# A change to a kernel

A Trainium2 kernel in Tile. Each change is traced through the code before it is run; then its result is given, and at the end why.

## The kernel

This version passes the check below. Parts that the changes do not touch are left out, as marked.

~~~python
import functools
import itertools
from contextlib import ExitStack
import concourse.bass as bass
import concourse.tile as tile
from concourse import mybir
from concourse._compat import with_exitstack
from concourse.expressions import smin
from concourse.masks import make_identity
F32 = mybir.dt.float32
I32 = mybir.dt.int32
U32 = mybir.dt.uint32
AF = mybir.ActivationFunctionType
ALU = mybir.AluOpType
AX = mybir.AxisListType
P = 128
GB = 4
BUFS = 2
PACE = dict(free=0.26, edges=0.225, one=0.288, fronts=0.255, sums=0.255)
SLOTS = 32
FIRST = 16
EXTRA = SLOTS - FIRST
QUAD = 4
ZERO = 1024
NG = EXTRA // QUAD
XT = 6
HOLD = 40
FAR = 6
AHEAD = 3
LEAD = 4
TOP = 16.0
def bcast_rows(a: bass.AP, n: int) -> bass.AP:
    return bass.AP(tensor=a.tensor, offset=a.offset, ap=[[0, P], [1, n]])
def after(tc, ins, others, kind, why):
    dep = mybir.DependencyInfo(kind, mybir.DependencyReason.DATA)
    for o in others:
        tc.add_manual_dep(ins.ins, o.ins.name, dep, reason=why)
class Scatters:
    def __init__(self, tc, key):
        self.tc, self.key, self.all, self.ended = tc, key, [], None
    def add(self, ins):
        tc = self.tc
        keep = [o.ins for o in self.all[:1]]
        tc.declare_no_dep(ins.ins, group=self.key, keep=keep, reason="distinct rows")
        tc.add_to_no_dep_group(self.key, ins.ins)
        if self.all:
            after(tc, ins, self.all[:1], mybir.DependencyClass.NoSync, "behind the first scatter")
        self.all.append(ins)
    def before(self, reader):
        after(self.tc, reader, self.all, mybir.DependencyClass.Sync, "reads what was scattered")
# ... lines 51 to 78 left out
):
    nc = tc.nc
    B, N, D = x.shape
    NT = N // P
    DH = D // P
    HN = 512
    NV = N // HN
    HT = HN // P
    QN = HN // 2
    const = ctx.enter_context(tc.tile_pool(name="const", bufs=1))
    dram = ctx.enter_context(tc.tile_pool(name="dram", bufs=1, space=bass.MemoryType.DRAM))
    small = ctx.enter_context(tc.tile_pool(name="small", bufs=4))
    psum = []
    def bank():
        return psum[-1].tile([P, HN], F32, tag="bank", name="bank")
    def psum_pool(stack, name, bufs):
        psum.append(stack.enter_context(tc.tile_pool(name=name, bufs=bufs, space=bass.MemoryType.PSUM)))
        return psum[-1]
    recent = []
    BACK = 24
    def paced(ins, back=6):
        if recent:
            after(tc, ins, [recent[max(0, len(recent) - back)]], mybir.DependencyClass.Sync, "keeps pace")
        return ins
    def product(*args, **kw):
        recent.append(nc.tensor.matmul(*args, **kw))
        del recent[:-BACK]
        return recent[-1]
    turn = [0]
    by_scalar = [True]
    def evacuate(dst, src):
        turn[0] += 1
        if turn[0] % 2 and not by_scalar[0]:
            nc.vector.tensor_copy(dst, src)
        else:
            nc.scalar.activation(dst, src, AF.Copy)
    adj_sb = const.tile([P, NT, N], F32, name="adj_sb")
    adj_v = adj.rearrange("(t p) v -> p t v", p=P)
    def load_wm(pool, queue):
        wm = pool.tile([P, DH, D], F32, name="wm")
        queue.dma_start(wm, g0_Wm.rearrange("(c p) k -> p c k", p=P))
        nc.vector.tensor_scalar(wm, wm, beta3, None, ALU.mult)
        return wm
    def load_w1(pool, queue):
        w = pool.tile([P, DH, 3, D], F32, name="w1")
        for s, a in enumerate((g0_W1[:D], g0_W1[D:], g0_Wa)):
            queue.dma_start(w[:, :, s, :], a.rearrange("(c p) k -> p c k", p=P))
        return w
    def with_beta2(w):
        return nc.vector.tensor_scalar(w[:, :, 2, :], w[:, :, 2, :], beta2, None, ALU.mult)
    ident = const.tile([P, P], F32, name="ident")
    make_identity(nc, ident)
    def column(a, name):
        t = const.tile([P, DH], F32, name=name)
        nc.gpsimd.dma_start(t, a.rearrange("(h p) -> p h", p=P))
        return t
    def everywhere(a, n, name):
        t = const.tile([P, n], F32, name=name)
        nc.gpsimd.dma_start(t, bcast_rows(a, n))
        return t
# ... lines 139 to 141 left out
    def transpose_weight(dst, src):
        ps = bank()
        for dh in range(DH):
            for eh in range(DH):
                at = (dh * DH + eh) * P
                nc.tensor.transpose(ps[:, at : at + P], src[:, eh, dh * P : (dh + 1) * P], ident)
        nc.scalar.activation(dst, ps.rearrange("p (h d) -> p h d", h=DH), AF.Copy)
    class Attention:
        def __init__(self, W1, W2, b2, bias2, name):
            self.W1 = W1
            self.w2 = column(W2, f"{name}_w2")
            self.b2 = everywhere(b2, 1, f"{name}_b2")
            self.bias2 = column(bias2, f"{name}_bias2c")
            self.wT = const.tile([P, DH, D + 1], F32, name=f"{name}_wT")
            self.name = name
        def prepare(self, nat, pool=None):
            transpose_weight(self.wT[:, :, :D], nat)
            ps = bank()
            for dh in range(DH):
                for oh in range(DH):
                    nc.tensor.matmul(
                        ps[:, dh : dh + 1], nat[:, oh, dh * P : (dh + 1) * P], self.w2[:, oh : oh + 1],
                        start=oh == 0, stop=oh == DH - 1,
                    )
            nc.vector.tensor_copy(self.wT[:, :, D], ps[:, :DH])
            if pool is None:
                return
            self.rows = pool.tile([P, DH, P], F32, name=f"{self.name}_rows")
            for dh in range(DH):
                nc.vector.tensor_copy(self.rows[:, dh, :], self.wT[:, dh, D : D + 1].to_broadcast([P, P]))
# ... lines 172 to 187 left out
    def load_naturals(stage):
        t = stage(3 * DH * D).rearrange("p (i c k) -> p i c k", i=3, c=DH)
        for i, a in enumerate((g1_W, gat2.W1, gat3.W1)):
            nc.sync.dma_start(t[:, i], a.rearrange("(c p) k -> p c k", p=P))
        return t
    def prepare(t, pool=None):
        transpose_weight(l1wT, t[:, 0])
        for i, gat in enumerate((gat2, gat3)):
            gat.prepare(t[:, 1 + i], pool)
    adjT_d = dram.tile([NT, P, N], F32, name="adjT_d")
    zb_d = dram.tile([B, P, DH * N], F32, name="zb_d")
    hw_d = dram.tile([B, P, NT * D], F32, name="hw_d")
    hT_d = dram.tile([GB, P, DH * N], F32, name="hT_d")
    NGR = B // GB
    u_d = [dram.tile([N, GB * D], F32, name=f"u{g}_d") for g in range(NGR)]
    v_d = [dram.tile([N, GB * D], F32, name=f"v{g}_d") for g in range(NGR)]
    DUMP = N * N
    SPARE = DUMP + XT * QUAD * P
    dense = [dram.tile([SPARE + N * SLOTS, GB], F32, name=f"dense{i}_d") for i in range(BUFS)]
    TABLE = NG * NT * P
    WORDS = 16
    extra_d = dram.tile([2 * TABLE, WORDS], F32, name="extra_d")
    y_d = dram.tile([N, 2 * D], F32, name="y_d")
    part_d = dram.tile([XT * P + P, 2 * D], F32, name="part_d")
    row_d = dram.tile([2, B, (NT + 1) * P], F32, name="row_d")
    slot_v = const.tile([P, NT, SLOTS], U32, name="slot_v")
    slot_a = const.tile([P, NT, SLOTS], F32, name="slot_a")
    slot_at = const.tile([P, NT, SLOTS], U32, name="slot_at")
    x_node = const.tile([P, XT, 1 + QUAD], U32, name="x_node")
    x_at = const.tile([P, XT, QUAD], U32, name="x_at")
    x_a = const.tile([P, XT, QUAD], F32, name="x_a")
    def zero_pieces(i):
        flat = dense[i][:DUMP].rearrange("(c p r) b -> c p (r b)", p=P, r=ZERO // GB)
        return [flat[c] for c in range(flat.shape[0])]
    def load_h(pool, b, pieces=1):
        h = pool.tile([P, NT, D], F32, tag="wide", name="h")
        n = NT // pieces
        for t in range(0, NT, n):
            nc.sync.dma_start(h[:, t : t + n, :], x[b, t * P : (t + n) * P].rearrange("(t p) d -> p t d", p=P))
        return h
    def node_pairs(t):
        return t.rearrange("p (h n) -> p h n", h=DH)
    def load_kept(pools, b):
        h = load_h(pools[0], b)
        hT = node_pairs(pools[0].tile([P, DH * N], F32, tag="wide", name="hT"))
        nc.sync.dma_start(hT.rearrange("p h n -> p (h n)"), hT_d[b])
        return h, hT
    def turned(pool, h):
        hT = node_pairs(pool.tile([P, DH * N], F32, tag="wide", name="hT"))
        for v in range(NV):
            for dh in range(DH):
                ps = bank()
                for c in range(HT):
                    t = v * HT + c
                    nc.tensor.transpose(ps[:, c * P : (c + 1) * P], h[:, t, dh * P : (dh + 1) * P], ident)
                evacuate(hT[:, dh, v * HN : (v + 1) * HN], ps)
        return hT
    def edge_sides(st_pool, b, w1, hT):
        g, bl = divmod(b, GB)
        for t0 in range(0, NT, 2):
            st = st_pool.tile([P, 2, 3, D], F32, tag="st", name="st")
            for c in range(2):
                t = t0 + c
                ps, ps2 = bank(), bank()
                for dh in range(DH):
                    product(
                        ps, hT[:, dh, t * P : (t + 1) * P], w1[:, dh, :2, :].rearrange("p s k -> p (s k)"),
                        start=dh == 0, stop=dh == DH - 1,
                    )
                for dh in range(DH):
                    product(
                        ps2[:, :D], hT[:, dh, t * P : (t + 1) * P], w1[:, dh, 2, :],
                        start=dh == 0, stop=dh == DH - 1,
                    )
                nc.scalar.activation(st[:, c, :2, :], ps.rearrange("p (s k) -> p s k", s=2), AF.Copy)
                nc.scalar.activation(st[:, c, 2, :], ps2[:, :D], AF.Copy)
                yield 2.6
            ts = slice(t0, t0 + 2)
            for side, d in ((0, u_d[g]), (1, v_d[g])):
                view = d.rearrange("(t p) (c k) -> p t c k", p=P, c=GB)
                nc.sync.dma_start(view[:, ts, bl, :], st[:, :, side, :])
            nc.sync.dma_start(hw_d[b].rearrange("p (t d) -> p t d", t=NT)[:, ts, :], st[:, :, 2, :])
    def messages(pools, h, hT):
        mT = node_pairs(pools[1].tile([P, DH * N], F32, tag="wide", name="mT"))
        for dh in range(DH):
            for v in range(NV):
                cols = slice(v * HN, (v + 1) * HN)
                ps = bank()
                for ut in range(NT):
                    product(
                        ps, h[:, ut, dh * P : (dh + 1) * P], adj_sb[:, ut, cols],
                        start=ut == 0, stop=ut == NT - 1,
                    )
                nc.vector.tensor_tensor(mT[:, dh, cols], ps, hT[:, dh, cols], ALU.mult)
                yield 6.9
        return mT
    def without_edges(pools, b, hT, mT, wm):
        zb = node_pairs(pools[1].tile([P, DH * N], F32, tag="wide", name="zb"))
        for v in range(NV):
            cols = slice(v * HN, (v + 1) * HN)
            for eh in range(DH):
                ps = bank()
                for dh in range(DH):
                    product(
                        ps, wm[:, dh, eh * P : (eh + 1) * P], mT[:, dh, cols], start=dh == 0, stop=dh == DH - 1,
                    )
                nc.vector.scalar_tensor_tensor(zb[:, eh, cols], hT[:, eh, cols], beta1, ps, ALU.mult, ALU.add)
            yield 3.4
        nc.sync.dma_start(zb_d[b], zb.rearrange("p h n -> p (h n)"))
    NF = NG * NT
    to_u = const.tile([P, NF], U32, name="to_u")
    with ExitStack() as stack:
        prep = stack.enter_context(tc.tile_pool(name="prep", bufs=4))
        prep1 = stack.enter_context(tc.tile_pool(name="prep1", bufs=1))
        early = stack.enter_context(tc.tile_pool(name="early", bufs=8))
        psum_pool(stack, "psum", 8)
        def first_group():
            for b in range(GB):
                hT = turned(early, hs[b])
                nc.sync.dma_start(hT_d[b], hT.rearrange("p h n -> p (h n)"))
                yield 2.4
                yield from edge_sides(prep, b, w1, hT)
        w1 = load_w1(prep1, nc.scalar)
# ... lines 311 to 316 left out
        zero = prep1.tile([P, ZERO], F32, name="zero")
        nc.gpsimd.memset(zero, 0.0)
        ones = prep1.tile([P, P], F32, name="ones")
        nc.gpsimd.memset(ones, 1.0)
        below = prep1.tile([P, P], F32, name="below")
# ... lines 322 to 324 left out
        spare_row = prep1.tile([P, NF], F32, name="spare_row")
# ... lines 326 to 328 left out
        empty = prep1.tile([P, XT, WORDS], F32, name="empty")
# ... lines 330 to 343 left out
        nb2 = const.tile([P, 1], F32, name="nb2")
        zbias = const.tile([P, DH], F32, name="zbias")
        l1wT = const.tile([P, DH, D], F32, name="l1wT")
# ... lines 347 to 349 left out
        def clear():
            if zeros:
                paced(nc.scalar.dma_start(zeros.pop(0), zero))
        def more(n):
            for _ in range(n):
                next(work, None)
        there = prep1.tile([P, NT], F32, name="there")
        for t in range(NT):
            more(4)
            row = adj_sb[:, t, :]
            left = prep.tile([P, N], F32, tag="left", name="left")
# ... lines 361 to 373 left out
        full = prep1.tile([P, NG, NT], F32, name="full")
# ... lines 375 to 382 left out
        held = prep1.tile([P, NT, SLOTS], F32, name="held")
        nc.vector.tensor_scalar(held, slot_a, 0.0, None, ALU.is_gt)
        counts = prep1.tile([P, 4], F32, name="counts")
# ... lines 386 to 388 left out
        twice = prep1.tile([P, NT, SLOTS - 1], F32, name="twice")
# ... lines 390 to 392 left out
        missed = prep1.tile([P, 1], F32, name="missed")
# ... lines 394 to 399 left out
        total = prep1.tile([P, NF], F32, name="total")
# ... lines 401 to 403 left out
        while step < NF:
            nxt = prep1.tile([P, NF], F32, name=f"run{step}")
# ... lines 406 to 409 left out
        fits = prep1.tile([P, 1], F32, name="fits")
        nc.vector.tensor_scalar(fits, run[:, NF - 1 : NF], float(XT * P), None, ALU.is_le)
        ok = const.tile([P, 1], I32, name="ok")
        nc.vector.scalar_tensor_tensor(ok, ps3[:, :1], 0.0, fits, ALU.is_equal, ALU.mult)
        to = prep1.tile([P, NF], F32, name="to")
# ... lines 415 to 426 left out
    def layers(pools, b, edge_sums, h, hT, w1, wm):
        wide, row, part = pools
        def wtile(name):
            return wide.tile([P, DH * N], F32, tag="wide", name=name)
        def feat_major(name):
            return wtile(name).rearrange("p (h n) -> p h n", h=DH)
        def node_major(name):
            return wtile(name).rearrange("p (t d) -> p t d", t=NT)
        mT = feat_major("mT")
# ... lines 436 to 475 left out
        for v in range(NV):
            cols = slice(v * HN, (v + 1) * HN)
            sums = [bank() for _ in range(DH)]
            for jt in range(NT):
                a = part.tile([P, HN], F32, tag="part", name="adjT_in")
# ... lines 481 to 491 left out
        def gat(xT, weights, name, emit):
            wT, rows, b2, bias2 = weights.wT, weights.rows, weights.b2, weights.bias2
            frow = row.tile([P, N], F32, tag="row", name="frow")
# ... lines 495 to 502 left out
            fcol = small.tile([P, NT], F32, name="fcol")
# ... lines 504 to 516 left out
            for v in range(NV):
                cols = slice(v * HN, (v + 1) * HN)
                eT = [wtile("eT").rearrange("p (t n) -> p t n", n=HN) for _ in range(2)]
                total = small.tile([P, HT], F32, name="total")
                for c in range(HT):
                    it = v * HT + c
                    t = row.tile([P, N], F32, tag="row", name="t")
                    nc.scalar.activation(t, frow, AF.Identity, bias=fcol[:, it : it + 1])
                    nc.vector.scalar_tensor_tensor(t, t, 0.01, t, ALU.mult, ALU.max)
                    low = small.tile([P, 1], F32, name="low")
# ... lines 527 to 540 left out
                share = small.tile([P, HT], F32, name="share")
# ... lines 542 to 547 left out
                shares = part.tile([P, HN], F32, tag="part", name="shares")
# ... lines 549 to 564 left out
        def store(v, o):
            back = wtile("back").rearrange("p (t d) -> p t d", d=D)
            for c in range(HT):
                it = v * HT + c
                ps = bank()
                for dh in range(DH):
                    nc.tensor.transpose(ps[:, dh * P : (dh + 1) * P], o[:, dh, it * P : (it + 1) * P], ident)
                evacuate(back[:, c, :], ps[:, :D])
            nc.sync.dma_start(
                out[b, v * HN : (v + 1) * HN].rearrange("(t p) d -> p t d", p=P), back[:, :HT, :]
            )
        yield from gat(x2T, gat3, "x3T", store)
    with tc.If(listed > 0) as arm:
        with ExitStack() as stack:
            zs = stack.enter_context(tc.tile_pool(name="zs", bufs=2, reuse_waits="tile"))
            slot_pool = stack.enter_context(tc.tile_pool(name="slots", bufs=LEAD + 2, reuse_waits="tile"))
            wide_z = stack.enter_context(tc.tile_pool(name="wide_z", bufs=4, reuse_waits="tile"))
            wide_t = stack.enter_context(tc.tile_pool(name="wide_t", bufs=5, reuse_waits="tile"))
            psum_pool(stack, "banks", 8)
            gd_pool = stack.enter_context(tc.tile_pool(name="gd", bufs=4, reuse_waits="tile"))
            gc_pool = stack.enter_context(tc.tile_pool(name="gc", bufs=2, reuse_waits="tile"))
            put = [Scatters(tc, f"scores {g}") for g in range(NGR)]
            finished = []
            TW = NT * (D + 1)
            def gather(dst, src, at, **how):
                return nc.gpsimd.indirect_dma_start(
                    out=dst, out_offset=None, in_=src[:], in_offset=bass.IndirectOffsetOnAxis(ap=at, axis=0), **how,
                )
            def scatter(dst, at, src):
                return nc.gpsimd.indirect_dma_start(
                    out=dst[:], out_offset=bass.IndirectOffsetOnAxis(ap=at, axis=0), in_=src, in_offset=None,
                )
            def score_steps(pool):
                W = GB * D
# ... lines 599 to 606 left out
                node = pool.tile([P, NT], F32, name="node")
# ... lines 608 to 610 left out
                spare = pool.tile([P, NT, SLOTS], F32, name="spare")
# ... lines 612 to 615 left out
                held = pool.tile([P, NT, SLOTS], F32, name="held")
                where = pool.tile([P, NT, SLOTS], F32, name="where")
                def search(part, t):
                    for lo in range(part.start, part.stop, 8):
                        sl = slice(lo, lo + 8)
                        nc.vector.max_index(slot_v[:, t, sl], slot_a[:, t, sl], adj_sb[:, t, :])
                def places(part):
                    n = part.stop - part.start
                    nc.vector.tensor_scalar(held[:, :, part], slot_a[:, :, part], 0.0, None, ALU.is_gt)
                    at = where[:, :, part]
                    nc.vector.scalar_tensor_tensor(
                        at, node.unsqueeze(2).to_broadcast([P, NT, n]), float(N), slot_v[:, :, part], ALU.mult, ALU.add
                    )
                    nc.vector.tensor_tensor(at, at, spare[:, :, part], ALU.subtract)
                    nc.vector.tensor_tensor(at, at, held[:, :, part], ALU.mult)
                    nc.vector.tensor_tensor(slot_at[:, :, part], at, spare[:, :, part], ALU.add)
                own, others = slice(0, FIRST), slice(FIRST, SLOTS)
                for t in range(NT):
                    search(own, t)
                    if t == 0:
                        sources(us, *tiles[0])
# ... lines 637 to 640 left out
                def to_extra_rows():
                    rows = pool.tile([P, NG, NT, WORDS], F32, name="xrows")
                    nc.gpsimd.memset(rows, 0.0)
                    for q in range(NG):
                        sl = slice(FIRST + QUAD * q, FIRST + QUAD * (q + 1))
                        nc.vector.tensor_copy(rows[:, q, :, 0], node)
                        nc.vector.tensor_copy(rows[:, q, :, 1 : 1 + QUAD], slot_v[:, :, sl])
                        nc.vector.tensor_copy(rows[:, q, :, 1 + QUAD : 1 + 2 * QUAD], slot_a[:, :, sl])
                        nc.vector.tensor_copy(rows[:, q, :, 1 + 2 * QUAD : 1 + 3 * QUAD], slot_at[:, :, sl])
                    moved = Scatters(tc, "extra rows")
                    for q in range(NG):
                        for t in range(NT):
                            k = q * NT + t
                            moving.append((moved, extra_d, to_u[:, k : k + 1], rows[:, q, t, :]))
                    return moved
                def from_extra_rows(moved):
                    got = pool.tile([P, XT, WORDS], F32, name="got")
                    moved.before(paced(nc.sync.dma_start(got, extra_d[: XT * P].rearrange("(i p) w -> p i w", p=P))))
                    return got
                def unpack(got):
                    paced(nc.vector.tensor_copy(x_node, got[:, :, : 1 + QUAD]))
                    nc.vector.tensor_copy(x_a, got[:, :, 1 + QUAD : 1 + 2 * QUAD])
                    nc.vector.tensor_copy(x_at, got[:, :, 1 + 2 * QUAD : 1 + 3 * QUAD])
                ending = []
                def done(group):
                    if ending and put[ending[0]] is group and all(w[0] is not group for w in waiting):
                        finished.append(ending.pop(0))
                moved, got, arrive = None, None, 0
                later = mybir.DependencyClass.NoSync
                for n, (g, t, k) in enumerate(todo):
                    if n + LEAD < len(todo):
                        last = fetch(us, zt, *todo[n + LEAD])
                    for _ in range(0 if n < HOLD else 2 if n % 2 and len(waiting) > 4 else 1):
                        if waiting:
                            group, *what = waiting.pop(0)
                            ins = scatter(*what)
                            group.add(ins)
                            after(tc, ins, [last], later, "behind the gather")
                            done(group)
                    if moving:
                        group, *what = moving.pop(0)
                        ins = scatter(*what)
                        group.add(ins)
                        after(tc, ins, [last], later, "behind the gather")
                        arrive = n + 12
                    slots, _, at, av = lists(t)
                    z, u = zt.pop((g, t, k)), us[g, t]
                    if k == 0:
                        ss[t] = small.tile([P, FIRST, GB], F32, tag="s", name="s")
                    s = ss[t]
                    if k == 0 and (g, t) in follows:
                        sources(us, *follows[g, t])
                    paced(nc.vector.tensor_tensor(z, z, u, ALU.add))
                    zk = z.rearrange("p (c k) -> p c k", k=D)
                    nc.vector.scalar_tensor_tensor(
# ... lines 696 to 699 left out
                    if n < NT:
                        search(others, n)
                    if n == NT:
                        places(others)
                    if n == NT + 4:
                        moved = to_extra_rows()
                    if k == slots - 1:
# ... lines 707 to 710 left out
                        gt = small.tile([P, FIRST, GB], F32, tag="g", name="gt")
# ... lines 712 to 715 left out
                        for j in range(slots):
                            waiting.append((put[g], dense[g % BUFS], at[:, j : j + 1], gt[:, j, :]))
                        if t == last_of[g]:
                            ending.append(g)
                            while waiting and g == NGR - 1:
                                group, *what = waiting.pop(0)
                                group.add(scatter(*what))
                                done(group)
                    if moved and not moving and n == arrive:
                        got = from_extra_rows(moved)
                    if got is not None and n == arrive + 24:
                        unpack(got)
                    yield
            def lists(t):
                if t < NT:
                    return FIRST, slot_v[:, t, :], slot_at[:, t, :], slot_a[:, t, :]
                return QUAD, x_node[:, t - NT, 1:], x_at[:, t - NT, :], x_a[:, t - NT, :]
            def sources(us, g, t):
                u = us[g, t] = zs.tile([P, GB * D], F32, tag="u", name="u")
                paced(nc.scalar.activation(
                    u.rearrange("p (c k) -> p c k", k=D), b1r[:, None, :].to_broadcast([P, GB, D]), AF.Copy
                ))
                if t < NT:
                    nc.gpsimd.dma_start(u, u_d[g][t * P : (t + 1) * P, :], accum_op=ALU.add)
                else:
                    gather(u, u_d[g], x_node[:, t - NT, 0:1], compute_op=ALU.add)
            def fetch(us, zt, g, t, k):
                z = zt[g, t, k] = slot_pool.tile([P, GB * D], F32, tag="z", name="z")
                return gather(z, v_d[g], lists(t)[1][:, k : k + 1])
            class Side:
                def __init__(self, steps):
                    self.steps, self.owed = steps, 0.0
                def along(self, main, pace=PACE):
                    for us in main:
                        self.owed += us * pace[doing[0]]
                        while self.owed >= 1:
                            self.owed -= 1
                            next(self.steps, None)
            def ttile(name):
                return wide_t.tile([P, TW], F32, tag="wide", name=name)
            def node_major(name):
                return ttile(name)[:, : NT * D].rearrange("p (t d) -> p t d", t=NT)
            first_hw, first_gd = [], []
            def load_gd(g, v, ut, **pace):
                view = dense[g % BUFS][:DUMP].rearrange("(t p v) b -> t p v b", p=P, v=N)
                gd = gd_pool.tile([P, QN, GB], F32, tag="gd", name="gd")
                ins = nc.sync.dma_start(gd, view[ut][:, v * QN : (v + 1) * QN, :])
                put[g].before(paced(ins, **pace))
                return gd
            def load_hw(b):
                hw = node_major("hw")
                nc.sync.dma_start(hw, hw_d[b].rearrange("p (t d) -> p t d", t=NT))
                return hw
            def load_z(g):
                z = [node_pairs(wide_z.tile([P, DH * N], F32, tag="wide", name="z")) for _ in range(GB)]
                def load(i):
                    return nc.sync.dma_start(z[i], node_pairs(zb_d[g * GB + i]))
                z_loads.extend((load, i) for i in range(GB))
                return z
            z_loads = []
            doing = ["free"]
            with ExitStack() as first:
                own1 = first.enter_context(tc.tile_pool(name="own1", bufs=1, reuse_waits="tile"))
                st_pool = first.enter_context(tc.tile_pool(name="st", bufs=2, reuse_waits="tile"))
                side = Side(score_steps(own1))
                pools = (wide_t, wide_z)
                next_up = load_kept(pools, 0)
                wm = load_wm(own1, nc.sync)
                zero = own1.tile([P, ZERO], F32, name="zero")
                nc.gpsimd.memset(zero, 0.0)
                def stage(n):
                    return st_pool.tile([P, 2 * 3 * D], F32, tag="st", name="stage")[:, :n]
                def score_free():
                    yield from turn_adj(
                        lambda n: wide_z.tile([P, DH * N], F32, tag="wide", name="stage")
                    )
                    h, hT = next_up
                    for b in range(B):
                        if b == 1:
                            nat = load_naturals(stage)
                            w1 = load_w1(own1, nc.sync)
                        if b == 2:
                            paced(with_beta2(w1))
                        if b >= GB:
                            yield from edge_sides(st_pool, b, w1, hT)
                        if b == B - 1:
                            first_hw.extend(load_hw(i) for i in range(GB - 1))
                            first_gd.extend(load_gd(0, 0, ut) for ut in range(4))
                        mT = yield from messages(pools, h, hT)
                        now = hT
                        if b + 1 < GB:
                            h, hT = load_kept(pools, b + 1)
                        elif b + 1 < B:
                            h = load_h(pools[0], b + 1)
                            hT = turned(pools[0], h)
                            yield 2.4
                        yield from without_edges(pools, b, now, mT, wm)
# ... lines 813 to 815 left out
                def with_zeros(main):
                    for n, us in enumerate(main):
                        if 7 < n < 40 or n > 40 and n % 3 == 0:
                            clear()
                        yield us
                side.along(with_zeros(score_free()))
                assert not zeros
            two = stack.enter_context(tc.tile_pool(name="two", bufs=2, reuse_waits="tile"))
            three = stack.enter_context(tc.tile_pool(name="three", bufs=3, reuse_waits="tile"))
            four = stack.enter_context(tc.tile_pool(name="four", bufs=4, reuse_waits="tile"))
            ea = adj_sb
            first_hw.append(load_hw(GB - 1))
            loaded = [(first_hw, load_z(0))]
            to_load, to_exp = list(range(NT)), []
            later = []
            def tick():
                for what in later:
                    what[0] -= 1
                for what in [w for w in later if w[0] <= 0]:
                    later.remove(what)
                    what[1]()
            def catch_up():
                while later:
                    later.pop(0)[1]()
            def front(x, weights, row=None):
                doing[0] = "fronts"
                wT = weights.wT
                f = ttile("feats").rearrange("p (t d) -> p t d", t=NT)
                for jt in range(NT):
                    ps = bank()
                    for dh in range(DH):
                        product(
                            ps[:, : D + 1], x[:, dh, jt * P : (jt + 1) * P], wT[:, dh, :],
                            start=dh == 0, stop=dh == DH - 1,
                        )
                    nc.scalar.activation(f[:, jt, :], ps[:, : D + 1], AF.Copy)
                    if jt % 4 == 1:
                        tick()
                    yield 0.86
                made = {}
                if row is None:
                    top = small.tile([P, 1], F32, tag="top", name="top")
                    nc.vector.tensor_reduce(top, f[:, :, D], AX.X, ALU.max)
                    later.append([1, lambda: scales(f, weights, made, top)])
                else:
                    column = small.tile([P, NT + 1], F32, tag="column", name="column")
                    nc.vector.tensor_copy(column[:, :NT], f[:, :, D])
                    nc.vector.tensor_reduce(column[:, NT:], f[:, :, D], AX.X, ALU.max)
                    later.append([2, lambda: to_row(f, weights, made, row, column)])
                return made
            def to_row(f, weights, made, row, column):
                r = two.tile([P, N], F32, tag="rho", name="rho")
                tops = two.tile([P, P], F32, tag="tops", name="tops")
                ps = bank()
                nc.tensor.transpose(ps[: NT + 1, :P], column, ident)
                nc.scalar.activation(r[: NT + 1, :P], ps[: NT + 1, :P], AF.Copy)
                nc.sync.dma_start(row.rearrange("(t p) -> t p", p=P), r[: NT + 1, :P])
                nc.sync.dma_start(r, bcast_rows(row[:N], N))
                nc.sync.dma_start(tops, bcast_rows(row[N:], P))
                later.append([4, lambda: from_row(f, weights, made, r, tops)])
            def from_row(f, weights, made, r, tops):
                sh = small.tile([P, 4], F32, tag="shift", name="shift")
                paced(nc.vector.tensor_reduce(sh[:, 0:1], tops, AX.X, ALU.max))
                nc.vector.scalar_tensor_tensor(sh[:, 3:4], weights.b2, 2.0, sh[:, 0:1], ALU.mult, ALU.add)
                nc.scalar.activation(r, r, AF.Relu, bias=sh[:, 3:4])
                scaled(f, made, r, sh)
            def scales(f, weights, made, top):
                b2 = weights.b2
                r = two.tile([P, N], F32, tag="rho", name="rho")
                sh = small.tile([P, 4], F32, tag="shift", name="shift")
# ... lines 886 to 901 left out
            def scaled(f, made, r, sh):
                ta = small.tile([P, NT], F32, tag="tau", name="tau")
                nc.vector.tensor_scalar(sh[:, 1:2], sh[:, 0:1], -0.01, None, ALU.mult)
                nc.vector.tensor_scalar(sh[:, 2:3], sh[:, 0:1], -0.99, None, ALU.mult)
                nc.scalar.activation(r, r, AF.Exp, scale=-0.99)
                nc.scalar.activation(ta, f[:, :, D], AF.Exp, bias=sh[:, 2:3], scale=0.99)
                nc.scalar.activation(f[:, :, D], f[:, :, D], AF.Exp, bias=sh[:, 1:2], scale=0.01)
                for jt in range(NT):
                    nc.scalar.activation(f[:, jt, :D], f[:, jt, :D], AF.Identity, scale=f[:, jt, D : D + 1])
                made.update(f=f, r=r, ta=ta)
            def sums(made, v, finish, early=None):
                doing[0] = "sums"
                while "f" not in made:
                    tick()
                f, r, ta = made["f"], made["r"], made["ta"]
                ms = made.setdefault("m", [])
                steps = made.setdefault("steps", [(w, jt) for w in range(NV) for jt in range(NT)])
                acc = [bank() for _ in range(HT)]
                for jt in range(NT):
                    while steps and len(ms) < AHEAD:
                        w, kt = steps.pop(0)
                        cols = slice(w * HN, (w + 1) * HN)
                        m = four.tile([P, HN], F32, tag="m", name="m")
                        nc.vector.scalar_tensor_tensor(
                            m, r[:, cols], ta[:, kt : kt + 1], ea[:, kt, cols], ALU.max, ALU.mult
                        )
                        ms.append(m)
                    m = ms.pop(0)
                    for c in range(HT):
                        product(
                            acc[c][:, : D + 1], m[:, c * P : (c + 1) * P], f[:, jt, :],
                            start=jt == 0, stop=jt == NT - 1,
                        )
                    if jt % 2 == 0:
                        tick()
                    if early:
                        early(v, jt)
                    yield 1.7
                finish(v, acc)
                yield 1.2
            def exponential(jt):
                paced(nc.scalar.activation(ea[:, jt, :], ea[:, jt, :], AF.Exp), 16)
            def with_edges(g, hw, z):
                doing[0] = "edges"
                for v in range(N // QN):
                    cols = slice(v * QN, (v + 1) * QN)
                    acc = [[bank() for _ in range(DH)] for _ in range(GB)]
                    for ut in range(NT):
                        gd = first_gd.pop(0) if first_gd else load_gd(g, v, ut, back=BACK)
                        gc = gc_pool.tile([P, GB, QN], F32, tag="gc", name="gc")
# ... lines 952 to 997 left out
            def onto(z, cols, sums):
                for i in range(2):
                    for eh in range(DH):
                        r = four.tile([P, HN], F32, tag="m", name="r")[:, : cols.stop - cols.start]
                        nc.scalar.activation(r, sums(i, eh), AF.Relu, bias=l1b[:, eh : eh + 1])
                        nc.vector.tensor_tensor(z[i][:, eh, cols], z[i][:, eh, cols], r, ALU.add)
            def neighbours(y, z, cols):
# ... lines 1005 to 1007 left out
                for jt in range(NT):
                    a = three.tile([P, HN], F32, tag="a", name="adjT_in")[:, :n]
# ... lines 1010 to 1019 left out
            def layer_one(z):
                y = yield from projected(z)
                for v in range(NV):
                    yield from neighbours(y, z, slice(v * HN, (v + 1) * HN))
            def by_lists(msg):
                spares = [gd_pool.tile([P, QN, GB], F32, tag="gd", name="msg") for _ in range(4)]
# ... lines 1026 to 1037 left out
                def fetch_row(t, k):
                    z = got[t, k] = slot_pool.tile([P, GB * D], F32, tag="z", name="z")[:, : 2 * D]
                    if t < NT and k >= FIRST:
                        at = (k - FIRST) * NT + t
                        gather(z, part_d, to_u[:, at : at + 1])
                    else:
                        gather(z, y_d, lists(t)[1][:, k : k + 1])
# ... lines 1045 to 1075 left out
            def second(z, i):
                def finish(v, acc):
                    cols = slice(v * HN, (v + 1) * HN)
                    share = small.tile([P, HT], F32, tag="share", name="share")
                    for c in range(HT):
                        nc.vector.reciprocal(share[:, c : c + 1], acc[c][:, D : D + 1])
                    vals = []
                    for c in range(HT):
                        if c % 2 == 0:
                            pair = four.tile([P, 2, D + 1], F32, tag="st", name="val")
                        val = pair[:, c % 2, :D]
                        nc.scalar.activation(val, acc[c][:, :D], AF.Identity, scale=share[:, c : c + 1])
                        vals.append(val)
                    def turn_back():
                        ps = [bank() for _ in range(DH)]
                        for c in range(HT):
                            for dh in range(DH):
                                nc.tensor.transpose(
                                    ps[dh][:, c * P : (c + 1) * P], vals[c][:, dh * P : (dh + 1) * P], ident
                                )
                        for dh in range(DH):
                            nc.vector.scalar_tensor_tensor(
                                z[i][:, dh, cols], ps[dh], gat2.bias2[:, dh : dh + 1], z[i][:, dh, cols],
                                ALU.add, ALU.add,
                            )
                    later.append([2, turn_back])
                return finish
            def third(z, i, b):
                turned_back = []
                def early(v, jt):
                    if v == 0 and jt == 2:
                        for dh in range(DH):
                            nc.scalar.activation(
                                z[i][:, dh, :], z[i][:, dh, :], AF.Identity, bias=gat3.bias2[:, dh : dh + 1]
                            )
                    if jt < NT - 2:
                        return
                    ps = bank()
                    for k in range(2):
                        it = v * HT + (jt - NT + 2) * 2 + k
                        for dh in range(DH):
                            nc.tensor.transpose(
                                ps[:, k * D + dh * P : k * D + (dh + 1) * P],
                                z[i][:, dh, it * P : (it + 1) * P], ident,
                            )
                    turned_back.append(ps)
                def finish(v, acc):
                    for c in range(0, HT, 2):
                        ps = turned_back.pop(0)
                        it = v * HT + c
                        st = four.tile([P, 2, D + 1], F32, tag="st", name="st")
                        share = small.tile([P, 2], F32, tag="share", name="share")
                        for k in range(2):
                            nc.scalar.activation(st[:, k, :], acc[c + k][:, : D + 1], AF.Copy)
                        nc.vector.reciprocal(share, st[:, :, D])
                        for k in range(2):
                            nc.vector.scalar_tensor_tensor(
                                st[:, k, :D], st[:, k, :D], share[:, k : k + 1], ps[:, k * D : (k + 1) * D],
                                ALU.mult, ALU.add,
                            )
                        to = out[b + i, it * P : (it + 2) * P].rearrange("(t p) d -> p t d", p=P)
                        later.append([1, functools.partial(nc.scalar.dma_start, to, st[:, :, :D])])
                return finish, early
            def pair_layers(b, z, first):
# ... lines 1140 to 1154 left out
            def group_layers(g, z):
                made = {}
                def fronts(layer, i, row=True):
                    row = row_d[layer, g * GB + i] if row else None
                    made[layer, i] = yield from front(z[i], (gat2, gat3)[layer], row)
                order = [(layer, i) for layer in range(2) for i in range(GB)]
# ... lines 1161 to 1163 left out
                for n, (layer, i) in enumerate(order):
                    if n + 1 < len(order):
                        yield from fronts(*order[n + 1])
                    if n == 2 * GB - 2:
                        hw, nz = [load_hw((g + 1) * GB + k) for k in range(GB - 1)], load_z(g + 1)
                        for _ in range(2):
                            load, k = z_loads.pop(0)
                            load(k)
                    ends = third(z, i, g * GB) if layer else (second(z, i),)
                    yield from sums(made[layer, i], 0, *ends)
                    if n == 2 * GB - 1:
                        hw.append(load_hw((g + 1) * GB + GB - 1))
                        load, k = z_loads.pop(0)
                        load(k)
                        soon(g + 1)
                    yield from sums(made[layer, i], 1, *ends)
                loaded.append((hw, nz))
                catch_up()
            def soon(g):
                if g in finished:
                    first_gd.extend(load_gd(g, 0, ut) for ut in range(4))
            def far_ahead(z, main):
                both = y_d.rearrange("(t p) (i d) -> p t i d", p=P, i=2)
                y = yield from projected(z, lambda i, ts, y: nc.sync.dma_start(both[:, ts, i, :], y))
                gone, far = 0.0, Side(by_lists(msg))
                rest = neighbours(y, z, slice(FAR * P, N))
                def slots():
                    nonlocal gone
                    for us in itertools.chain(rest, main):
                        gone += us
                        yield us * (0.68 if gone < 82 else 0.61)
                far.along(slots(), dict.fromkeys(PACE, 1))
                for _ in far.steps:
                    pass
                yield 0
            msg = []
            for g in range(NGR):
                hw, z = loaded.pop(0)
                while g not in finished:
                    next(side.steps)
                side.along(with_edges(g, hw, z))
                if g < NGR - 1:
                    side.along(group_layers(g, z))
                else:
                    for _ in far_ahead(z[2:], pair_layers(g * GB, z[:2], layer_one(z[:2]))):
                        pass
                    for _ in pair_layers(g * GB + 2, z[2:], from_lists(z[2:], msg)):
                        pass
            assert next(side.steps, "end") == "end"
            psum.pop()
    with arm.Else():
        with ExitStack() as stack:
            wide = stack.enter_context(tc.tile_pool(name="dwide", bufs=9))
            row = stack.enter_context(tc.tile_pool(name="drow", bufs=6))
            hid_pool = stack.enter_context(tc.tile_pool(name="dhid", bufs=8))
            part = stack.enter_context(tc.tile_pool(name="dpart", bufs=4))
            own = stack.enter_context(tc.tile_pool(name="dstrip", bufs=1))
            psum_s = stack.enter_context(tc.tile_pool(name="dpsum_s", bufs=1, space=bass.MemoryType.PSUM))
            psum_pool(stack, "dpsum", 6)
            w1, wm = load_w1(own, nc.scalar), load_wm(own, nc.scalar)
            with_beta2(w1)
            def stage(n):
                return wide.tile([P, DH * N], F32, tag="wide", name="stage")[:, :n]
# ... lines 1227 to 1229 left out
            Q = 32
            NQ = P // Q
            strip = own.tile([P, DH, 2 * Q - 1], F32, name="strip")
# ... lines 1233 to 1235 left out
            def every_pair(hT):
                preU = wide.tile([P, DH * N], F32, tag="wide", name="preU").rearrange("p (h n) -> p h n", h=DH)
                preV = wide.tile([P, DH * N], F32, tag="wide", name="preV").rearrange("p (h n) -> p h n", h=DH)
                for kh in range(DH):
                    for v in range(NV):
                        cols = slice(v * HN, (v + 1) * HN)
                        for side, dst in ((0, preU), (1, preV)):
                            ps = bank()
                            for dh in range(DH):
                                nc.tensor.matmul(
                                    ps, w1[:, dh, side, kh * P : (kh + 1) * P], hT[:, dh, cols],
                                    start=dh == 0, stop=dh == DH - 1,
                                )
# ... lines 1249 to 1252 left out
                def edge_sums(h, aT):
                    acc = {}
                    n_relu = 0
                    for ut in range(NT):
                        s = psum_s.tile([P, NV, HN], F32, name="s")
                        for r in range(Q):
                            for kh in range(DH):
                                hid = []
                                for j in range(NQ):
                                    u = ut * P + j * Q + r
                                    t = hid_pool.tile([P, N], F32, tag="hid", name="hid")
# ... lines 1264 to 1280 left out
                        g = row.tile([P, N], F32, tag="row", name="g")
# ... lines 1282 to 1302 left out
_INS = [
# ... lines 1304 to 1310 left out
def kernel(**inputs):
# ... lines 1312 to 1318 left out
    for name in _INS:
        a = _np.ascontiguousarray(inputs[name])
        arrays[f"in_{name}_dram"] = a
        args.append(nc.dram_tensor(f"in_{name}_dram", a.shape, _mybir.dt.from_np(a.dtype), kind="ExternalInput").ap())
    shape = tuple(_np.shape(inputs["x"]))
    args.append(nc.dram_tensor("out_0_dram", shape, F32, kind="ExternalOutput").ap())
# ... lines 1325 to 1329 left out
~~~

## The check

Each version is built for the chip and then run in the instruction-level simulator with its race detector on. The run must end, and the outputs must be finite and agree with the reference within bounds. A version can fail by a data race, a semaphore race, a deadlock, NaN or inf, wrong values, a read of memory that it has not written, or a refusal by the build. The simulator fills memory that was never written with NaN and refuses most reads of bytes that still belong to an earlier tile. Tile gives a tile its slot at its first write; tiles of one tag take their slots in the order in which the code first writes them, while other ready work may be reordered; a deadlock over slots is found when the kernel is built. The race detector takes semaphore waits and drains, with what follows from them, as order. Queue order serves between TensorE's matmuls and transposes, except in the row-tile case below; on another engine it does not order a compute instruction's write after an earlier compute instruction's read, whatever the distance. It also counts as data races, when nothing orders them, two engines on one PSUM bank and 32-partition quadrant, reads included; two matmuls from different row tiles of one tiling mode into one bank and quadrant; and two Pool instructions in which different Q7 cores both read or both write the same 16 partitions, the cores being counted from each operand's start partition. A wait on an engine's compute instruction covers its earlier compute instructions. Most reads of SBUF or PSUM bytes last written under another tensor's name are refused, padding included.

## Change 1, to the kernel above

~~~diff
--- before.py
+++ after.py
@@ -28,6 +28,7 @@
 FAR = 6
 AHEAD = 3
 LEAD = 4
+SPREAD = range(10, 34)
 TOP = 16.0
 def bcast_rows(a: bass.AP, n: int) -> bass.AP:
     return bass.AP(tensor=a.tensor, offset=a.offset, ap=[[0, P], [1, n]])
@@ -697,11 +698,12 @@
                     )
                     for c in range(GB):
                         nc.scalar.activation(zk[:, c, :], zk[:, c, :], AF.Copy, accum_out=s[:, k, c : c + 1])
-                    if n < NT:
-                        search(others, n)
-                    if n == NT:
+                    if n % 3 and SPREAD.start <= n < SPREAD.stop:
+                        lo, t = divmod((n - SPREAD.start) * 2 // 3, NT)
+                        search(slice(FIRST + 8 * lo, FIRST + 8 * lo + 8), t)
+                    if n == SPREAD.stop:
                         places(others)
-                    if n == NT + 4:
+                    if n == SPREAD.stop + 4:
                         moved = to_extra_rows()
                     if k == slots - 1:
                         sv = s[:, :slots, :].rearrange("p s c -> p (s c)")
@@ -790,29 +792,44 @@
                         lambda n: wide_z.tile([P, DH * N], F32, tag="wide", name="stage")
                     )
                     h, hT = next_up
+                    rest = iter(())
                     for b in range(B):
                         if b == 1:
                             nat = load_naturals(stage)
                             w1 = load_w1(own1, nc.sync)
                         if b == 2:
                             paced(with_beta2(w1))
+                        after_h = None
+                        if b + 1 < GB:
+                            after_h = load_kept(pools, b + 1)
+                        elif b + 1 < B:
+                            after_h = load_h(pools[0], b + 1), None
+                        steps = messages(pools, h, hT)
                         if b >= GB:
-                            yield from edge_sides(st_pool, b, w1, hT)
+                            sides = edge_sides(st_pool, b, w1, hT)
+                            for _ in range(2):
+                                yield next(sides)
+                            yield from rest
+                            yield from sides
+                        else:
+                            yield next(steps)
+                            yield from rest
                         if b == B - 1:
                             first_hw.extend(load_hw(i) for i in range(GB - 1))
                             first_gd.extend(load_gd(0, 0, ut) for ut in range(4))
-                        mT = yield from messages(pools, h, hT)
+                        mT = yield from steps
                         now = hT
-                        if b + 1 < GB:
-                            h, hT = load_kept(pools, b + 1)
-                        elif b + 1 < B:
-                            h = load_h(pools[0], b + 1)
-                            hT = turned(pools[0], h)
-                            yield 2.4
-                        yield from without_edges(pools, b, now, mT, wm)
+                        if after_h:
+                            h, hT = after_h
+                            if hT is None:
+                                hT = turned(pools[0], h)
+                                yield 2.4
+                        rest = without_edges(pools, b, now, mT, wm)
+                        yield next(rest)
                         if b == 1:
                             prepare(nat)
                             yield 3
+                    yield from rest
                 def with_zeros(main):
                     for n, us in enumerate(main):
                         if 7 < n < 40 or n > 40 and n % 3 == 0:
~~~

### Trace

1. Hunks in order.
 - Constants: adds `SPREAD = range(10, 34)`.
 - score_steps: `search(others, n)` for n < NT becomes one 8-slot search per selected step, writing part of `slot_v`. `places(others)` moves from n == NT to n == 34, and `to_extra_rows()` from n == NT + 4 to n == 38.
 - score_free: the loads of `h`/`hT` for b + 1 (tag "wide" of `wide_t`, 5 slots) move ahead of `messages`. `without_edges` becomes a generator `rest`, whose first step runs in pass b and whose remainder runs in pass b + 1. `mT` and `zb` sit in `wide_z` (4 slots), and PSUM goes through `bank()`. `edge_sides` is split around `rest`.

2. Sizes. `edge_sides` multiplies with `w1[:, dh, :2, :]` of 2·D columns into a `bank()` of HN = 512 and views it as `s=2`, so D = 256 and DH = 2. The value of N is not printed. The new range holds 24 steps, of which `n % 3` keeps 16. The old code searched slots 16..31 in two blocks of 8 for each of NT tiles, 2·NT searches. Sixteen searches fit NT = 8, N = 1024, NV = 2. The `wide` tiles of h, hT, mT and zb hold DH·N = NT·D, true for any N.

3. `wide_t` slots: does the early load need a sixth tile? First writes go h0, hT0, h1, hT1, h2, hT2, and so on.
 - Pass b = 0 writes h1 and hT1: four live.
 - Pass b = 1 writes h2 and hT2. hT2 takes the slot of h0, whose last reader is `messages` of pass 0, already emitted. hT0 is kept for `rest`. Live: hT0, h1, hT1, h2, hT2, five in all.
 - Pass b = 2 writes h3 in the slot of hT0, whose last reader is `rest` of 0, emitted in pass 1 by `yield from rest`. hT3 takes h1's slot.
 - Pass b = 3 loads h4 in the slot of hT1, whose `rest` ran in pass 2. hT4 is written by `turned` after `messages(3)`, into h2's slot.
 - In the last pass, `after_h` is None and `load_hw` writes three tiles after `yield from rest`. They replace the previous pair and the hT before that, all with readers already emitted. The current h and hT plus three make five.
 No tile waits on a reader that the code emits later.

4. `wide_z` slots: mT0, zb0, mT1, zb1 fill four. At b = 1, `yield next(steps)` writes mT1 while mT0 and zb0 remain open for `rest`: three live. zb1 is fourth, and mT2 reuses mT0 after `rest` of 0. For b >= GB, `rest` completes before `messages` starts at `mT = yield from steps`. The final `yield from rest` after the loop closes the last zb store before `load_z(0)`. Room suffices.

5. Generator mechanics. `steps = messages(...)` runs nothing until its first `next`. `yield next(sides)` twice emits tiles 0 and 1, the store being left to the next resumption. `st` of that pair stays open while `rest` runs, which uses no `st`. The first `next(rest)` runs v = 0 and stops at `yield 3.4`; `prepare(nat)` at b = 1 then runs with no bank held across the yield, since `scalar_tensor_tensor` has already been emitted for each `ps`. `now`, `mT` and `wm` are bound when the generator is made, so rebinding `hT` does not disturb them. This part holds.

6. The search schedule: do the 16 kept steps cover 16 distinct (lo, t)? The lines are `if n % 3 and SPREAD.start <= n < SPREAD.stop:` and `lo, t = divmod((n - SPREAD.start) * 2 // 3, NT)`.
 - n = 10: 10 % 3 = 1, kept; 0·2 // 3 = 0, giving (0, 0).
 - n = 11: kept; 1·2 // 3 = 0, giving (0, 0) again.
 - n = 12: 12 % 3 = 0, skipped; it would have given 4 // 3 = 1.
 - n = 13: 6 // 3 = 2. n = 14: 8 // 3 = 2. n = 15 is skipped; it would have given 3.
 - n = 22: 24 // 3 = 8, giving (1, 0); n = 23: 26 // 3 = 8, the same.
 - n = 31: 42 // 3 = 14. n = 32: 44 // 3 = 14. n = 33 is skipped; it would have given 15.
 The range starts at 10, where 10 % 3 = 1, so the skipped offsets are 2, 5, 8 and so on, exactly the ones that yield odd quotients. Only 0, 2, …, 14 are searched, each twice. With NT = 8, tiles 1, 3, 5 and 7 get no search for slots 16..31.

7. Who else writes those bytes? `slot_v` is `const.tile([P, NT, SLOTS], U32)`. The printed writer is `nc.vector.max_index(slot_v[:, t, sl], ...)` in `search`; the own part, `slice(0, FIRST)`, covers slots 0..15 for every t. Lines 361 to 373 and parts of score_steps are left out, so an earlier fill cannot be excluded, though none is printed. Without one, `slot_v[:, 1, 16:32]` is unwritten.

8. Readers. At n = 34, `places(others)` reads `slot_v[:, :, part]` for all t in its `scalar_tensor_tensor`, so the unwritten words are read there. At n = 38, `nc.vector.tensor_copy(rows[:, q, :, 1 : 1 + QUAD], slot_v[:, :, sl])` reads them once more. The scatter sends them to `extra_d`, `unpack` fills `x_node`, and `fetch` gathers `v_d[g]` rows by `lists(t)[1][:, k : k + 1]`. A garbage uint32 index there lies far beyond the N rows of `v_d`. For held slots, `slot_at` would carry a bad scatter index too.

9. Does the later hand-over reach its readers in time? `moved` is set at n = 38; with NG·NT = 32 scatters, `moving` empties around n = 70, `arrive` = 82, and `unpack` runs at 106. The first NT lists take 128 steps per group if they lead `todo`; that order is left out. The extra list's fetch would then start at 124 and its `sources` at 112 or later. That hand-over is not late on the printed lines.

10. Weighing. The slots and generators of score_free close: the riskiest reuse there, hT0 by h3, follows `yield from rest`. The integer division leaves half of the second-half searches undone on every schedule, a fault of program text rather than timing. The first meeting is the read of never-written `slot_v` in `places`, or the out-of-bounds gather that follows from it. An unseen earlier fill would turn this into wrong values. The forecast is a read of memory never written, or an access out of bounds.

Verdict before the run: it reads memory that it has not written, or goes out of bounds (chance of passing: 3 in 100).

### Result

The version read memory that it had not written, or went out of bounds.

~~~text
RuntimeError: Attempt to read data for sbuf tensor slot_v_93 (id: 11) accessed memory that's partially uninitialized
~~~

## Trying a fix

Step 6 found this fault: `slot_v_93` is the `slot_v` whose odd tiles get no search for slots 16 to 31. The repair must number the 16 kept steps 0 to 15; rounding the quotient with `+ 1` does so and leaves the spread schedule alone.

~~~diff
--- before.py
+++ after.py
@@ -700,5 +700,5 @@
                         nc.scalar.activation(zk[:, c, :], zk[:, c, :], AF.Copy, accum_out=s[:, k, c : c + 1])
                     if n % 3 and SPREAD.start <= n < SPREAD.stop:
-                        lo, t = divmod((n - SPREAD.start) * 2 // 3, NT)
+                        lo, t = divmod(((n - SPREAD.start) * 2 + 1) // 3, NT)
                         search(slice(FIRST + 8 * lo, FIRST + 8 * lo + 8), t)
                     if n == SPREAD.stop:
~~~

Kept offsets 0, 1, 3, 4, up to 21, 22 now give 0, 1, 2, 3, up to 14, 15, so with NT = 8 both blocks of every tile are searched before `places(others)` at n = 34. The first fault may have hidden another in the reordered `score_free` or in the unpack at n = 106, since the order of `todo` is left out. The printed counts leave room, so a pass is likely. Chance of passing: 88 in 100.

The patched version passed the check.

The run confirms the cure: with the new rounding the version passes the check, though it was not run on a chip. The patch adds no order and gives up no part of the change; the searches stay spread over 16 steps. The pass agrees with NT = 8, which the forecast took from step 2 without a printed N. No run tested the `score_free` hunk alone, so the pass covers it only together with the rest.

## Why change 1 failed

The deciding rule is the simulator's, and the check lists the failure: most reads of memory that was never written are refused, so a loop that fills a tile piecewise has to reach every piece that such a later read covers and that nothing else has written. The refused read is likely in `places(others)`. Before the change, `search(others, n)` took both 8-slot blocks of one tile at every n < NT, with no filter between.

The kernel would likely go wrong on a chip too (not run): `slot_v` feeds gather indices through `x_node` and scatter positions through `slot_at`, so rows of the unsearched tiles with more than 16 held slots would use leftover bytes as indices. The Trainium skill's page on debugging hangs warns that a DMA to an invalid address can abort.

The trace in hindsight. The trace reached the real cause before the run; step 6 decided it, and its recount holds. The hand-over counts of step 9 hold too: 32 moves from n = 39 to 70, `arrive` = 82, `unpack` at 106.

Step 2 inferred NT = 8, since N is not printed; the pass of the patched version bears it out, because the 16 numbers 0 to 15 fill exactly two blocks of 8 tiles. Step 9's "`sources` at 112 or later" rested on `follows` and `todo`, which are left out. Step 7 left open an unseen earlier fill of `slot_v`; the message settles that no complete fill came before the refused read.

The first run stopped at the read, so it said nothing of the values after the edits to `score_free`. The patched version, which keeps those edits, ran to the end with values within bounds, which agrees with steps 3 to 5.

To carry over. When a loop over all tiles is spread over filtered steps, list the index each kept step yields and check that every one occurs at least once, because the filter's phase against the range start can drop half of them.
